# A change to a kernel

A Trainium2 kernel in raw Bass for eight cores. Each change is traced through the code before it is run; then its result is given, and at the end why.

## The inputs

From the reference program:

~~~python
kernel_name = 'mk_cond_resid_d4_seqx_r8_c6db6d'
~~~

The reference program's inputs, by name, type and shape, before any split over the cores:

~~~text
x: float32 [8, 128, 512]
itok_B_1_7: int32 [8]
itok_Bx16_0_63: int32 [8, 16]
itok_B_207_1644: int32 [8]
itok_B_0_2: int32 [8]
pos_BxS: int32 [8, 128]
itok_B_0_7: int32 [8]
mask_BxS_bf1: bool [8, 128]
L0_cond_weight: float32 [512, 512]
L0_cond_bias: float32 [512]
L0_cond_lora_a_weights: float32 [8, 16, 512]
L0_cond_lora_b_weights: float32 [8, 512, 16]
L0_cond_scaling_factors: float32 [8]
L1_cond_Wq: float32 [4096, 512]
L1_cond_Wk: float32 [1024, 512]
L1_cond_Wv: float32 [1024, 512]
L1_cond_Wo: float32 [512, 4096]
L1_cond_q_norm_w: float32 [128]
L1_cond_k_norm_w: float32 [128]
L1_cond_k_cache: float32 [64, 32, 8, 128]
L1_cond_v_cache: float32 [64, 32, 8, 128]
L2_cond_W: float32 [512, 512]
L2_cond_lora_A: float32 [5, 512, 32]
L2_cond_lora_B_w: float32 [512, 32]
L3_cond_wq: float32 [512, 4096]
L3_cond_wk: float32 [512, 1024]
L3_cond_wv: float32 [512, 1024]
L3_cond_wo: float32 [4096, 512]
L3_cond_aq: float32 [8, 512, 16]
L3_cond_bq: float32 [8, 16, 4096]
L3_cond_ak: float32 [8, 512, 16]
L3_cond_bk: float32 [8, 16, 1024]
L3_cond_av: float32 [8, 512, 16]
L3_cond_bv: float32 [8, 16, 1024]
L3_cond_ao: float32 [8, 4096, 16]
L3_cond_bo: float32 [8, 16, 512]
~~~

## The kernel

This version passes the check below. Parts that the changes do not touch are left out, as marked.

~~~python
from contextlib import ExitStack
import numpy as np
import concourse.bass as bass
from concourse import mybir
F32 = mybir.dt.float32
F32R = mybir.dt.float32r
I32 = mybir.dt.int32
U8 = mybir.dt.uint8
ALU = mybir.AluOpType
ACT = mybir.ActivationFunctionType
NCORES = 8
B, S, DM = 8, 128, 512
P = 128
CH = DM // P
HD = 128
HALF = HD // 2
G, HG = 8, 4
QW = HG * HD
KVW = 2 * HD
PW = QW + KVW
PAGES, PSIZE, NPP = 64, 32, 16
CACHE = NPP * PSIZE
CC = CACHE // P
KEYS = CACHE + S
# ... lines 25 to 28 left out
RANK0, RANK2, RANK3 = 16, 32, 16
OW = DM + RANK3
OH = OW // 2
BLOCK = 32
STACK = 3 * BLOCK
# ... lines 34 to 37 left out
FMAX = float(np.finfo(np.float32).max)
LORA_SCALING2 = 16 / 32
# ... lines 40 to 45 left out
W0_AT, WQKV1_AT, W2_AT, WQKV3_AT = 0, 1, 1 + G, 2 + G
IN_SLOTS, OUT_GROUPS = 8, 3
FIRST_SPLIT = WQKV1_AT + 2
ROW_A0, ROW_B0, ROW_A2, ROW_A3, ROW_BO3, ROW_KV = range(6)
N_ROWS = ROW_KV + CC * G // GPG
class Pair:
    def __init__(self, hi, lo):
        self.hi, self.lo = hi, lo
    def __getitem__(self, key):
        return Pair(self.hi[key], self.lo[key])
class AttentionSems:
    def __init__(self, sem, layer):
        self.q_done = sem(layer + "_q_done")
        self.kv_done = sem(layer + "_kv_done")
        self.q_sb = sem(layer + "_q_sb")
# ... lines 61 to 72 left out
        self.norm_done = sem(layer + "_norm_done")
        self.p_t = sem(layer + "_p_t")
        self.p_hi = sem(layer + "_p_hi")
        self.p_lo = sem(layer + "_p_lo")
        self.pv_done = sem(layer + "_pv_done")
        self.o_sb = sem(layer + "_o_sb")
        self.out_done = sem(layer + "_out_done")
class CachedSems(AttentionSems):
    def __init__(self, sem, layer):
# ... lines 82 to 89 left out
        self.vc_lo = sem(layer + "_vc_lo")
        self.summed = sem(layer + "_summed")
        self.scale_done = sem(layer + "_scale_done")
# ... lines 93 to 98 stand in the diff
        self.ao_sb = sem(layer + "_ao_sb")
class DenseSems:
    def __init__(self, sem, layer):
        self.a_in = sem(layer + "_a_in")
        self.a_hi = sem(layer + "_a_hi")
        self.a_split = sem(layer + "_a_split")
        self.b_in = sem(layer + "_b_in")
        self.low_done = sem(layer + "_low_done")
        self.low_sb = sem(layer + "_low_sb")
        self.sum_done = sem(layer + "_sum_done")
        self.x_added = sem(layer + "_x_added")
def build(nc, d, out):
    with ExitStack() as ctx:
        def sb(name, shape, dt=F32):
            return ctx.enter_context(nc.sbuf_tensor(name, shape, dt))
# ... lines 114 to 117 left out
        def sem(name):
            return ctx.enter_context(nc.semaphore(name))
        x = sb("x", [P, DM])
        xT = pair("xT", [P, CH, S])
        xT_f = sb("xT_f", [P, CH, S])
        w_in_st = sb("w_in_st", [P, IN_SLOTS, PW])
        w_in = pair("w_in", [P, 2, CH, PW])
        w_out = sb("w_out", [P, OUT_GROUPS, HG, OW])
# ... lines 126 to 132 left out
        probs = sb("probs", [P, HG, KEYS])
        pT = pair("pT", [P, 3, QW])
        qkv = sb("qkv", [P, PW])
# ... lines 136 to 161 left out
        a0 = sb("a0", [P, CH * RANK0])
        a2_st = sb("a2_st", [P, CH * RANK2])
        a2 = pair("a2", [P, CH * RANK2])
        a3_st = sb("a3_st", [P, CH * 3 * RANK3])
        a3 = pair("a3", [P, CH, 2 * BLOCK])
# ... lines 167 to 172 stand in the diff
        b3_st, b3_hi, b3_lo = (kv_st[:].rearrange("p t c w -> p (t c w)")[:, i * PW:(i + 1) * PW] for i in range(3))
        b3_all = Pair(b3_hi.bitcast(F32R), b3_lo.bitcast(F32R))
        ao_st = sb("ao_st", [P, G, HG * RANK3])
        o_low = sb("o_low", [P, RANK3])
        o_lowT = low[0:RANK3]
        warm = sb("warm", [P, 1])
        neg_half = sb("neg_half", [P, HG + 1])
        tp0, tp1, pq, po = ps("tp0"), ps("tp1"), ps("pq"), ps("po")
        sc = [ps("sc0", 1024), ps("sc1", 1024)]
        kcT_ps, qT_ps, kT_ps1, kT_ps3 = (sc[1][:, 512:1024], sc[1][:, 0:QW], sc[0][:, 512:512 + S],
                                         tp1[:, KVW:KVW + S])
        pkv = tp1[:, 0:KVW]
# ... lines 185 to 191 stand in the diff
            "small_in", "fixed_in", "x_in", "const_in", "attn_in"))
        bias_in, norms_in = sem("bias_in"), sem("norms_in")
        w_in_arrived = [sem(f"w_in_arrived{i}") for i in range(IN_SLOTS)]
        w_out_arrived = [[sem(f"w_out_arrived{i}_{h}") for h in range(HG)] for i in range(OUT_GROUPS)]
        w_in_hi, w_in_split = ([sem(f"{n}{c}") for c in range(CH)] for n in ("w_in_hi", "w_in_split"))
# ... lines 197 to 204 left out
        norms_made, a3_zeroed, a3_hi, a3_split = (sem(n) for n in (
            "norms_made", "a3_zeroed", "a3_hi", "a3_split"))
# ... lines 207 to 212 stand in the diff
        def out_arrived(m, h):
            return w_out_arrived[m % OUT_GROUPS][h], 16 * (m // OUT_GROUPS + 1)
        def in_width(n):
            return DM if n in (W0_AT, W2_AT) else PW
        def in_slot(n, c):
            k = n * CH + c
# ... lines 219 to 225 stand in the diff
                eng.wait_ge(A.kv_done, g + 1)
        def split_count(n):
            return n - FIRST_SPLIT + 1
        def wait_in_free(eng, n):
            if n - 2 >= FIRST_SPLIT:
                wait_multiplied(eng, n - 2)
        def in_hi(eng, copy, n, c):
            slot, arrived = in_slot(n, c)
            wait_in_free(eng, n)
            eng.wait_ge(w_in_arrived[slot], arrived)
            w = in_width(n)
            copy(w_in.hi[:, n % 2, c, 0:w], w_in_st[:, slot, 0:w]).then_inc(w_in_hi[c], 1)
        def in_lo(eng, ops, n, c):
            slot, _ = in_slot(n, c)
            eng.wait_ge(w_in_hi[c], split_count(n))
            w = in_width(n)
            ops.tensor_tensor(w_in.lo[:, n % 2, c, 0:w], w_in_st[:, slot, 0:w],
                              w_in.hi[:, n % 2, c, 0:w].bitcast(F32), ALU.subtract)\
               .then_inc(w_in_split[c], 1)
        def wait_out_free(eng, m, h):
            used = m - OUT_GROUPS
            if used >= 0:
                A, g = (A1, used) if used < G else (A3, used - G)
                eng.wait_ge(A.out_done, HG * g + h + 1)
        def three(outp, left, right, start, stop):
            nc.tensor.matmul(outp, left.hi, right.hi, start=start, stop=False)
            nc.tensor.matmul(outp, left.hi, right.lo, start=False, stop=False)
            return nc.tensor.matmul(outp, left.lo, right.hi, start=False, stop=stop)
        def normalise(ops, first, end):
            p = probs[:, first:end, :]
            r = recip[:, first:end].rearrange("p (h o) -> p h o", o=1).to_broadcast([P, end - first, KEYS])
# ... lines 257 to 262 stand in the diff
        def kv_arrived(g):
            return kv_in[(g // GPG) % 2], 16 * CC * (g // GPG // 2 + 1)
        block = ctx.enter_context(nc.Block())
        @block.sync
        def _(sp):
            def load_in(n):
                src = (d["w0"] if n == W0_AT else d["w2"] if n == W2_AT else
                       d["wqkv1"][n - WQKV1_AT] if n < W2_AT else d["wqkv3"][n - WQKV3_AT])
# ... lines 271 to 273 left out
                for c in range(CH):
                    slot, _ = in_slot(n, c)
                    if used >= FIRST_SPLIT:
                        sp.wait_ge(w_in_split[c], split_count(used))
                    sp.dma_start(w_in_st[:, slot, 0:in_width(n)], src[:, c]).then_inc(w_in_arrived[slot], 16)
            def load_out(m):
                src = d["wo1"][m] if m < G else d["wo3"][m - G]
                for h in range(HG):
                    wait_out_free(sp, m, h)
                    sp.dma_start(w_out[:, m % OUT_GROUPS, h, 0:DM], src[:, h]).then_inc(out_arrived(m, h)[0], 16)
            def place_b3(g):
                if g >= 2:
                    sp.wait_ge(A3.q_done, g - 1)
                    sp.wait_ge(A3.kv_done, g - 1)
                for i, part in enumerate((b3_lo, b3_hi, b3_hi)):
                    for below, lo, hi in ((0, 0, QW + HD), (RANK3, QW + HD, PW)):
                        at = i * BLOCK + below
                        sp.dma_start(b3[at:at + RANK3, g % 2, lo:hi].bitcast(F32),
                                     part[g * RANK3:(g + 1) * RANK3, lo:hi]).then_inc(b3_placed[g % 2], 16)
            sp.dma_start(small[:], d["small"]).then_inc(small_in, 16)
            load_in(W0_AT)
            sp.dma_start(b_dense[RANK0:RANK0 + 1, 0:DM], d["bias"]).then_inc(bias_in, 16)
            sp.dma_start(norm_w[:], d["norms"].to_broadcast([P, 4, HALF])).then_inc(norms_in, 16)
            sp.wait_ge(D0.a_in, 16)
            load_in(WQKV1_AT)
            load_in(WQKV1_AT + 1)
            sp.dma_start(b_dense[0:RANK2, 0:DM], d["b2"]).then_inc(D2.b_in, 16)
            sp.dma_start(attn_u8[:], d["attn"].to_broadcast([P, S])).then_inc(attn_in, 16)
# ... lines 302 to 319 left out
            for half in range(2):
                at = slice(half * DM // 2, (half + 1) * DM // 2)
                sp.wait_ge(x_final, half + 1)
                sp.dma_start(out[:, at], x[:, at]).then_inc(out_stored, 16)
            sp.wait_ge(out_stored, 32)
        @block.tensor
        def _(pe):
            def transposes(outs_ins):
                for o, i in outs_ins:
                    last = nc.tensor.matmul(o, i, ident[:], start=True, stop=True, is_transpose=True)
# ... lines 330 to 345 stand in the diff
                    if flips is not None:
                        pe.wait_ge(t_f, 2 * flips - 1 + c // 2)
                    pe.wait_ge(w_in_arrived[slot], arrived)
                    last = nc.tensor.matmul(bank, xT_f[:, c], w_in_st[:, slot, lo:hi], start=(c == 0),
                                            stop=stop and c == CH - 1)
                    if c == CH - 2 and between is not None:
                        between()
                return last
            def weigh(bank, n, lo, hi, stop, flips=None, between=None):
                for c in range(CH):
                    if flips is not None:
                        pe.wait_ge(t_hi, 2 * (flips - 2) - 1 + c // 2)
                    pe.wait_ge(w_in_split[c], split_count(n))
                    w = w_in[:, n % 2, c, lo:hi]
                    nc.tensor.matmul(bank, xT.hi[:, c], w.hi, start=(c == 0), stop=False)
                    nc.tensor.matmul(bank, xT.hi[:, c], w.lo, start=False, stop=False)
                if flips is not None:
                    pe.wait_ge(t_lo, 2 * (flips - 2))
                if between is not None:
                    between()
                for c in range(CH):
                    last = nc.tensor.matmul(bank, xT.lo[:, c], w_in.hi[:, n % 2, c, lo:hi],
                                            start=False, stop=stop and c == CH - 1)
                return last
            def dense0():
                def low_ranks():
                    pe.wait_ge(D0.a_in, 16)
                    for c in range(CH):
                        last = nc.tensor.matmul(tp1[0:RANK0, 0:S], a0[:, c * RANK0:(c + 1) * RANK0], xT_f[:, c],
                                                start=(c == 0), stop=(c == CH - 1))
                    last.then_inc(D0.low_done, 1)
                weigh_whole(dense_ps, W0_AT, 0, DM, False, 1, low_ranks)
                pe.wait_ge(D0.b_in, 16)
                pe.wait_ge(bias_in, 16)
                pe.wait_ge(half_made, 1)
                pe.wait_ge(D0.low_sb, 1)
                nc.tensor.matmul(dense_ps, low[0:RANK0 + 1], b_dense[0:RANK0 + 1, 0:DM], start=False, stop=True)\
                    .then_inc(D0.sum_done, 1)
                keep_warm(4)
# ... lines 385 to 400 stand in the diff
                def flip_cached(g):
                    pe.wait_ge(*kv_arrived(g))
# ... lines 403 to 420 left out
                def project_q(g):
                    if cached and g >= 2:
                        pe.wait_ge(A.o_sb, g - 1)
# ... lines 424 to 435 left out
                    last.then_inc(A.q_done, 1)
# ... lines 437 to 441 left out
                def flip_q(g):
                    pe.wait_ge(A.roped_done, 2 if cached and g == 0 else 2 * g + 1)
                    transposes([(qT_ps[:, h * P:(h + 1) * P], roped[:, h * HD:(h + 1) * HD])
                                for h in range(HG)]).then_inc(A.qk_t, 1)
                def flip_k(g):
                    pe.wait_ge(A.roped_done, 2 * g + 2)
                    if not cached:
                        pe.wait_ge(A.v_hi, g + 1)
                    transposes([(kT_ps, roped[:, QW:QW + HD])]).then_inc(A.qk_t, 1)
# ... lines 451 to 467 left out
                def project_out(g, heads):
                    banks = ((po[:], 0, DM),) if cached else ((po[:, 0:OH], 0, OH), (po2, OH, OW))
                    m = first_out + g
                    pe.wait_ge(A.o_sb, g + 1)
                    if not cached:
                        pe.wait_ge(A.ao_sb, g + 1)
                    for h in heads:
# ... lines 475 to 486 stand in the diff
                        if cached and g > 0:
                            pe.wait_ge(A.q_sb, min(g + 2, G))
                            pe.wait_ge(A.rope_a, min(g + 3, G + 1))
                        if cached:
                            pe.wait_ge(A.vc_lo, g + 1)
                        pe.wait_ge(A.v_lo, g + 1)
                    pe.wait_ge(A.p_lo, chunks * g + c + 1)
                    three(po[:] if cached and g == 0 else o_ps, v[:, g % 2, c if cached else CC], pT[:, c % 3], c == 0, c == chunks - 1)\
                        .then_inc(A.pv_done, 1)
                def step1(g):
# ... lines 497 to 515 left out
                    pe.wait_ge(A.norm_done, g + 1)
                    flip_p(g, 0)
                    if not last:
                        pe.wait_ge(A.kv_sb, g + 2)
                        pe.wait_ge(A.v_hi, g + 2)
                    flip_p(g, 1)
# ... lines 522 to 532 stand in the diff
                        flip_k(g + 1)
                    times_v(g, 3, NCH)
                    times_v(g, 4, NCH)
                    if last:
                        project_out(g - 1, [3])
                def step3(g):
                    last = g == G - 1
                    pe.wait_ge(A.qk_hi, 2 * g + 2)
# ... lines 541 to 567 stand in the diff
                    project_q(0)
                    keep_warm(16)
                else:
                    project_q(0)
                    project_kv(0)
                    keep_warm(6)
                flip_q(0)
                flip_k(0)
# ... lines 576 to 582 stand in the diff
            flip_x(None)
# ... lines 584 to 590 stand in the diff
            nc.tensor.matmul(tp0[0:RANK3, 0:S], o_low[:], ident[:], start=True, stop=True,
                             is_transpose=True).then_inc(final_t, 1)
            pe.wait_ge(bo_in, 16)
            pe.wait_ge(final_sb, 1)
            for half in range(2):
                at = slice(half * DM // 2, (half + 1) * DM // 2)
                nc.tensor.matmul((tp1, pq)[half][:, 0:DM // 2], o_lowT, b_dense[0:RANK3, at], start=True, stop=True)\
                    .then_inc(final_sum, 1)
        @block.scalar
        def _(act):
            def copy(o, i, **kw):
                return nc.scalar.activation(o, i, ACT.Copy, **kw)
            def flip_whole(n):
                for half in range(2):
                    act.wait_ge(t_done, 2 * n - 1 + half)
                    copy(xT_f[:, 2 * half:2 * half + 2], flipped[half]).then_inc(t_f, 1)
            def flip_hi(n):
                for half in range(2):
                    act.wait_ge(t_done, 2 * n - 1 + half)
                    copy(xT.hi[:, 2 * half:2 * half + 2], flipped[half]).then_inc(t_hi, 1)
            def low_of(D, rank, scale):
                act.wait_ge(D.low_done, 1)
                act.wait_ge(half_made, 1)
                copy(low[0:rank], tp1[0:rank, 0:S], scale=scale).then_inc(D.low_sb, 1)
            def take_kv(A, g):
                if g >= 1:
                    act.wait_ge(A.v_lo, g)
                act.wait_ge(A.kv_done, g + 1)
                copy(qkv[:, QW:PW], pkv).then_inc(A.kv_sb, 1)
                copy(v.hi[:, g % 2, CC, :], pkv[:, HD:KVW]).then_inc(A.v_hi, 1)
# ... lines 621 to 626 stand in the diff
            def values_hi(g):
                act.wait_ge(*kv_arrived(g))
                copy(v.hi[:, g % 2, 0:CC, :], kv_of(g, HD, HD)).then_inc(A1.vc_hi, 1)
            def take_flipped_q(A, g, q):
                act.wait_ge(A.qk_t, 2 * g + 1)
                copy(q, qT_ps).then_inc(A.qk_hi, 1)
            def take_flipped_k(A, g, k, kT_ps):
                act.wait_ge(A.qk_t, 2 * g + 2)
                copy(k, kT_ps).then_inc(A.qk_hi, 1)
            def exp(A, g, h, width):
                act.wait_ge(A.masked, HG * g + h + 1)
                p = probs[:, h, 0:width]
                nc.scalar.activation(p, p, ACT.Exp, bias=neg_max[:, h:h + 1], scale=-1.0,
# ... lines 640 to 646 stand in the diff
                        act.wait_ge(A1.recip_done, 2 * g + h // 2 + 1)
                    copy(probs[:, h, :], probs[:, h, :], scale=recip[:, h:h + 1]).then_inc(A1.scaled, 1)
            def step1(g):
                last = g == G - 1
                between = g > 0 and not last
                if between:
                    in_hi(act, copy, g + 3, 3)
# ... lines 654 to 687 left out
                act.wait_ge(A1.pv_done, NCH * g + NCH)
                copy(o_of(g), po[:] if g == 0 else o_ps1).then_inc(A1.o_sb, 1)
            def split_b3():
                act.wait_ge(b3_in, 16)
                copy(b3_all.hi, b3_st).then_inc(b3_hi_made, 1)
            def step3(g):
                last = g == G - 1
                for h in range(HG):
                    exp(A3, g, h, S)
                if 0 < g < G - 2:
# ... lines 698 to 710 stand in the diff
                if g + 3 < G:
                    in_hi(act, copy, WQKV3_AT + g + 3, 2)
                    in_hi(act, copy, WQKV3_AT + g + 3, 3)
                act.wait_ge(A3.pv_done, g + 1)
                copy(o_of(g), o_ps3).then_inc(A3.o_sb, 1)
            act.dma_start(fixed[:], d["fixed"]).then_inc(fixed_in, 16)
            act.dma_start(x[:], d["x"]).then_inc(x_in, 16)
            act.dma_start(freqs[:], d["freqs"].to_broadcast([P, 2, HALF])).then_inc(const_in, 16)
# ... lines 719 to 723 left out
            act.wait_ge(D0.b_in, 16)
# ... lines 725 to 729 left out
            copy(xT.hi[:], xT_f[:]).then_inc(x1_hi, 1)
            values_hi(0)
            take_q(A1, 0)
            take_flipped_q(A1, 0, qT.hi[:])
            take_flipped_k(A1, 0, kT.hi[:, CACHE:KEYS], kT_ps1)
# ... lines 735 to 744 stand in the diff
            act.wait_ge(low3_done, 1)
            copy(low3_hi_q_kv[:], low3_ps).then_inc(low3_hi, 1)
            act.wait_ge(low3_hi, 1)
            for m in range(2):
# ... lines 749 to 761 stand in the diff
            act.wait_ge(final_t, 1)
            copy(o_lowT, tp0[0:RANK3, 0:S]).then_inc(final_sb, 1)
        @block.vector
        def _(dve):
            vec = nc.vector
            count = [0]
            def link(ins):
                count[0] += 1
                ins.then_inc(dve_step, 1)
                dve.wait_ge(dve_step, count[0])
            def lo_part(dst, src, hi_sem, value, lo_sem):
                dve.wait_ge(hi_sem, value)
                vec.tensor_tensor(dst.lo, src, dst.hi.bitcast(F32), ALU.subtract).then_inc(lo_sem, 1)
            def flip_lo(n):
                for half in range(2):
                    lo_part(xT[:, 2 * half:2 * half + 2], flipped[half], t_hi, 2 * (n - 2) - 1 + half, t_lo)
            def split_a(D, st, dst):
                dve.wait_ge(D.a_in, 16)
                vec.tensor_copy(dst.hi[:], st[:]).then_inc(D.a_hi, 1)
                lo_part(dst[:], st[:], D.a_hi, 1, D.a_split)
            def add_to_x(bank, added):
# ... lines 783 to 788 stand in the diff
            def row_numbers():
                dve.wait_ge(small_in, 16)
                link(vec.tensor_copy(small_f[:], small[:]))
                dve.wait_ge(fixed_in, 16)
                r = small_f[:, 0:N_ROWS]
                link(vec.tensor_tensor(r, r, fixed[:, 0:N_ROWS], ALU.mult))
                link(vec.tensor_tensor(r, r, fixed[:, N_ROWS:2 * N_ROWS], ALU.add))
                vec.tensor_copy(rows[:], r).then_inc(rows_made, 1)
            def turns_of_angles():
                length, at = small_f[:, N_ROWS:N_ROWS + 1], small_f[:, N_ROWS + 1:N_ROWS + 2]
# ... lines 799 to 816 left out
            def tables():
# ... lines 818 to 820 left out
                for t_cos, k in ((cos_q, 0), (cos_k, 1)):
                    vec.tensor_tensor(t_cos[:, 0, 0:HALF], cos1, norm_w[:, 2 * k], ALU.mult)
                    ins = vec.tensor_tensor(t_cos[:, 0, HALF:HD], cos1, norm_w[:, 2 * k + 1], ALU.mult)
# ... lines 824 to 838 left out
            def keys_lo(g):
                lo_part(kT[:, 0:CACHE], kcT_ps, A1.kc_hi, g + 1, A1.kc_lo)
            def q_lo(g):
                lo_part(qT[:], qT_ps, A1.qk_hi, 2 * g + 1, A1.qk_lo)
# ... lines 843 to 849 stand in the diff
                                         table[:, :, lo:hi].to_broadcast([P, n, hi - lo]), ALU.mult)
            def norm_sums(g, heads=range(HG + 1)):
                dve.wait_ge(A1.q_sb, g + 1)
                for h in heads:
                    if h == HG:
                        dve.wait_ge(A1.kv_sb, g + 1)
                    head = qkv[:, h * HD:(h + 1) * HD]
                    again = head if h == HG else pq[:, h * HD:(h + 1) * HD]
                    vec.tensor_tensor_reduce(
                        out=rope_a[:, h * HD:(h + 1) * HD], in0=again, in1=head, scale=1.0 / HD, scalar=EPS,
                        op0=ALU.mult, op1=ALU.add, accum_out=sumsq[:, h:h + 1]).then_inc(A1.summed, 1)
            def norm_sum0(h, scratch):
                head = qkv[:, h * HD:(h + 1) * HD]
                vec.tensor_tensor_reduce(
                    out=scratch, in0=head, in1=head, scale=1.0 / HD, scalar=EPS,
                    op0=ALU.mult, op1=ALU.add, accum_out=sumsq[:, h:h + 1]).then_inc(A1.summed, 1)
            def rope_k0():
                dve.wait_ge(A1.kv_sb, 1)
                norm_sum0(HG, qT3[:, 0:HD])
                product(rope_a, 0, QW, cos_k, 0, HD, 1).then_inc(A1.rope_a, 1)
# ... lines 870 to 873 left out
            def rope_q0():
                dve.wait_ge(A1.q_sb, 1)
                product(rope_a, 0, 0, cos_q, 0, HD, HG)
                product(rope_b, 0, 0, sin_q, HALF, HD, HG).then_inc(A1.rope_a, 1)
                dve.wait_ge(A1.rope_a, 2)
                dve.wait_ge(A1.rope_b, 2)
                vec.tensor_tensor(roped[:, 0:QW], rope_a[:, 0:QW], rope_b[:, 0:QW], ALU.add).then_inc(A1.roped_done, 1)
                for h in range(HG):
                    norm_sum0(h, oT[:, h * HD:(h + 1) * HD])
            def rope1(g):
                dve.wait_ge(A1.summed, (HG + 1) * (g + 1))
                product(rope_a, 0, 0, cos_q, 0, HD, HG, pq)
                product(rope_a, 0, QW, cos_k, 0, HD, 1).then_inc(A1.rope_a, 1)
            def rope_sum1(g):
                dve.wait_ge(A1.rope_a, g + 2)
                dve.wait_ge(A1.rope_b, 2 * g + 2)
                vec.tensor_tensor(roped[:], rope_a[:], rope_b[:], ALU.add).then_inc(A1.roped_done, 1)
            def rope3(g, between=None):
                dve.wait_ge(A3.q_sb, g + 1)
                product(rope_a, 0, 0, cos_3, 0, HD, HG, pq)
                product(rope_b, 0, 0, sin_3, HALF, HD, HG, pq).then_inc(A3.rope_a, 1)
# ... lines 895 to 901 left out
                product(rope_a, 0, QW, cos_3, 0, HD, 1).then_inc(A3.rope_a, 1)
# ... lines 903 to 906 left out
            def least1(g, h):
                dve.wait_ge(A1.score_done, HG * g + h + 1)
                halves = lambda t: t.rearrange("p (t k) -> p t k", t=2)
                vec.tensor_tensor_reduce(
                    out=halves(probs[:, h, :]), in0=halves(sc[h % 2][:])[:, :, 0:KH], in1=halves(mask1[:]),
                    scale=rstd[:, g % 2, h:h + 1], scalar=FMAX, op0=ALU.add, op1=ALU.min,
                    accum_out=neg_max[:, h:h + 1]).then_inc(A1.masked, 1)
            def step1(g):
                last = g == G - 1
                dve.wait_ge(A1.scale_done, g + 1)
                least1(g, 0)
# ... lines 918 to 926 stand in the diff
                if g == 0:
                    in_lo(dve, vec, g + 3, 3)
# ... lines 929 to 931 left out
                normalise(vec, 3 if last else 2, HG).then_inc(A1.norm_done, 1)
# ... lines 933 to 948 left out
                if not last:
                    k_lo(g + 1)
                    if g > 0:
                        in_lo(dve, vec, g + 3, 3)
            def step3(g):
                last = g == G - 1
                dve.wait_ge(A3.score_done, g + 1)
                for h in range(HG):
                    vec.tensor_tensor_reduce(
# ... lines 958 to 965 stand in the diff
                p = probs[:, :, 0:S]
                vec.tensor_tensor(p, p, recip[:].rearrange("p (h o) -> p h o", o=1).to_broadcast([P, HG, S]),
# ... lines 968 to 973 stand in the diff
                if 0 < g < G - 2:
                    in_lo(dve, vec, WQKV3_AT + g + 2, 2)
                if g > 0:
                    p_lo(A3, g, 0, 1)
                if 0 < g < G - 2:
                    in_lo(dve, vec, WQKV3_AT + g + 2, 3)
# ... lines 980 to 995 left out
            dve.wait_ge(x1_hi, 1)
            vec.tensor_tensor(xT.lo[:], xT_f[:], xT.hi[:].bitcast(F32), ALU.subtract).then_inc(x1_lo, 1)
# ... lines 998 to 1012 stand in the diff
            dve.wait_ge(low3_hi, 1)
            for m in range(2):
                at = slice(m * BLOCK, (m + 1) * BLOCK)
                vec.tensor_tensor(low3[2 * BLOCK:STACK, m], low3_ps[at], low3_hi_q_kv[at].bitcast(F32),
                                  ALU.subtract).then_inc(low3_lo, 1)
# ... lines 1018 to 1024 left out
            dve.wait_ge(A3.out_done, HG * G)
            vec.tensor_copy(o_low[:], po2[:, DM - OH:OH]).then_inc(final_low, 1)
            vec.tensor_tensor(x[:, 0:OH], x[:, 0:OH], po[:, 0:OH], ALU.add)
            link(vec.tensor_tensor(x[:, OH:DM], x[:, OH:DM], po2[:, 0:DM - OH], ALU.add))
            for half in range(2):
                at = slice(half * DM // 2, (half + 1) * DM // 2)
                dve.wait_ge(final_sum, half + 1)
                vec.tensor_tensor(x[:, at], x[:, at], (tp1, pq)[half][:, 0:DM // 2], ALU.add).then_inc(x_final, 1)
        @block.gpsimd
        def _(pool):
# ... lines 1035 to 1041 left out
            def sines1():
# ... lines 1043 to 1045 left out
                for t_sin, k in ((sin_q, 0), (sin_k, 1)):
                    gp.tensor_tensor(t_sin[:, 0, 0:HALF], sin1, norm_n[:, k], ALU.mult)
                    ins = gp.tensor_tensor(t_sin[:, 0, HALF:HD], sin1, norm_w[:, 2 * k], ALU.mult)
                ins.then_inc(tables_made, 1)
            def tables3():
# ... lines 1051 to 1054 left out
                gp.tensor_copy(sin_3[:, 0, HALF:HD], sin3).then_inc(tables_made, 1)
            def split_values(g):
                pool.wait_ge(A1.vc_hi, g + 1)
                dst = v[:, g % 2, 0:CC, :]
                gp.tensor_tensor(dst.lo, kv_of(g, HD, HD), dst.hi.bitcast(F32), ALU.subtract).then_inc(A1.vc_lo, 1)
            def split_v(A, g):
                pool.wait_ge(A.v_hi, g + 1)
                dst = v[:, g % 2, CC, :]
                gp.tensor_tensor(dst.lo, qkv[:, QW + HD:PW], dst.hi.bitcast(F32), ALU.subtract).then_inc(A.v_lo, 1)
# ... lines 1064 to 1068 left out
            def rope0():
                pool.wait_ge(A1.kv_sb, 1)
                rope_part(QW, 1, sin_k, 0, HALF)
                rope_part(QW, 1, sin_k, HALF, HD).then_inc(A1.rope_b, 1)
# ... lines 1073 to 1079 left out
                pool.wait_ge(A1.q_sb, 1)
                rope_part(0, HG, sin_q, 0, HALF).then_inc(A1.rope_b, 1)
                pool.wait_ge(A1.summed, HG + 1)
                gp.tensor_tensor(rstd[:, 0, 0:HG], sumsq[:, 0:HG], neg_half[:, 0:HG], ALU.pow).then_inc(A1.scale_done, 1)
            def rope1(g):
                pool.wait_ge(A1.q_sb, g + 1)
                for at, n, sin in ((0, HG, sin_q), (QW, 1, sin_k)):
# ... lines 1087 to 1089 left out
                    rope_part(at, n, sin, HALF, HD).then_inc(A1.rope_b, 1)
                pool.wait_ge(A1.summed, (HG + 1) * (g + 1))
                gp.tensor_tensor(rstd[:, g % 2, :], sumsq[:], neg_half[:], ALU.pow).then_inc(A1.scale_done, 1)
                if g > 1:
                    pool.wait_ge(A1.rope_b, 2 * g + 2)
                    pool.wait_ge(A1.rope_a, g + 2)
                    gp.tensor_tensor(roped[:], rope_a[:], rope_b[:], ALU.add).then_inc(A1.roped_done, 1)
# ... lines 1097 to 1100 left out
            def rope3(g):
                pool.wait_ge(A3.q_sb, g + 1)
                rope_part(0, HG, sin_3, 0, HALF).then_inc(A3.rope_b, 1)
                pool.wait_ge(A3.kv_sb, g + 1)
                rope_part(QW, 1, sin_3, 0, HALF)
                rope_part(QW, 1, sin_3, HALF, HD).then_inc(A3.rope_b, 1)
# ... lines 1107 to 1128 left out
            def split_b3():
                pool.wait_ge(b3_hi_made, 1)
                gp.tensor_tensor(b3_all.lo, b3_st, b3_hi, ALU.subtract).then_inc(b3_split, 1)
            def place_ao(g):
                used = g - OUT_GROUPS
                if used >= 0:
                    pool.wait_ge(A3.out_done, HG * (used + 1))
# ... lines 1136 to 1148 left out
            def split_a3():
# ... lines 1150 to 1153 left out
                for to, at in places:
                    gp.tensor_copy(a3.hi[:, :, to], src[:, :, at]).then_inc(a3_hi, 1)
# ... lines 1156 to 1169 left out
            gather(a0[:], d["a0"], ROW_A0).then_inc(D0.a_in, 16)
            gather(b_dense[0:RANK0], d["b0"], ROW_B0, RANK0).then_inc(D0.b_in, 16)
# ... lines 1172 to 1182 left out
            for g in range(G):
                step1(g)
                if g == 4:
                    gather(a2_st[:], d["a2"], ROW_A2).then_inc(D2.a_in, 16)
                    gather(a3_st[:], d["a3"], ROW_A3).then_inc(a3_in, 16)
                if g == 5:
# ... lines 1189 to 1191 left out
                    gp.affine_select(out=mask3[:], in_=mask3[:], compare_op=ALU.is_ge, fill=0.0, base=0,
                                     pattern=[[-1, S]], channel_multiplier=1).then_inc(mask3_made, 1)
                if g == 7:
                    split_a3()
            split_b3()
            pool.wait_ge(ao_in, 16)
# ... lines 1198 to 1204 stand in the diff
            pool.wait_ge(tables_made, 2)
            rope3(0)
            split_v(A3, 0)
            for c in range(2):
                in_lo(pool, gp, WQKV3_AT + 2, c)
            for g in range(G):
                step3(g)
def kernel(**inputs):
# ... lines 1213 to 1225 left out
    half = np.arange(HALF, dtype=np.float32)
# ... lines 1227 to 1234 left out
    for t in range(G // GPG):
        at = slice(ROW_KV + t * CC, ROW_KV + (t + 1) * CC)
# ... lines 1237 to 1289 left out
~~~

## The check

Each version is built for the chip and then run in the instruction-level simulator with its race detector on. The run must end, and the outputs must be finite and agree with the reference within bounds. A version can fail by a data race, a semaphore race, a deadlock, NaN or inf, wrong values, a read of memory that it has not written, or a refusal by the build. The simulator fills memory that was never written with NaN and refuses most reads of bytes that still belong to an earlier tile.

## Change 1, to the kernel above

~~~diff
--- before.py
+++ after.py
@@ -93,6 +93,7 @@
         self.scaled = sem(layer + "_scaled")
         self.pool_scaled = sem(layer + "_pool_scaled")
         self.x_added = sem(layer + "_x_added")
+        self.last_half = sem(layer + "_last_half")
 class AdaptedSems(AttentionSems):
     def __init__(self, sem, layer):
         super().__init__(sem, layer)
@@ -167,6 +168,8 @@
         b_dense = sb("b_dense", [RANK2, DM + 1])
         lora_scale = b_dense[0:RANK0, DM:DM + 1]
         low = sb("low", [RANK2, S])
+        low2 = sb("low2", [STACK, S], F32R)
+        b2 = sb("b2", [STACK, DM], F32R)
         low3_hi_q_kv = sb("low3_hi_q_kv", [2 * BLOCK, S], F32R)
         low3 = sb("low3", [STACK, 2, S], F32R)
         b3 = sb("b3", [STACK, 2, PW], F32R)
@@ -185,7 +188,10 @@
         o_ps1, o_ps3 = pq[:], sc[1][:, 512:1024]
         po2 = sc[0][:, 512:512 + OH]
         pT_ps = [tp0[:], tp1[:], sc[0][:, 0:512], tp0[:], tp1[:]]
+        pT_last = pT_ps[0:3] + [sc[1][:, 0:512], sc[1][:, 512:1024]]
         dense_ps = sc[0][:, 0:DM]
+        last_ps, dense2_ps = ([t[:, at:at + DM // 2] for at in (0, 512)] for t in (sc[1], sc[0]))
+        low2_ps = pq[0:RANK2, 0:S]
         low3_ps = tp0[0:2 * BLOCK, 0:S]
         flipped = [bank[:, 0:2 * S].rearrange("p (c s) -> p c s", c=2) for bank in (tp0, tp1)]
         small_in, fixed_in, x_in, const_in, attn_in = (sem(n) for n in (
@@ -207,6 +213,8 @@
         t_done, t_f, t_hi, t_lo = sem("t_done"), sem("t_f"), sem("t_hi"), sem("t_lo")
         x1_hi, x1_lo = sem("x1_hi"), sem("x1_lo")
         low3_done, low3_hi, low3_lo = sem("low3_done"), sem("low3_hi"), sem("low3_lo")
+        b2_scaled, b2_hi, b2_split, low2_hi, low2_lo = (sem(n) for n in (
+            "b2_scaled", "b2_hi", "b2_split", "low2_hi", "low2_lo"))
         final_low, final_t, final_sb, final_sum, x_final, out_stored = (sem(n) for n in (
             "final_low", "final_t", "final_sb", "final_sum", "x_final", "out_stored"))
         D0, A1, D2, A3 = DenseSems(sem, "d0"), CachedSems(sem, "a1"), DenseSems(sem, "d2"), AdaptedSems(sem, "a3")
@@ -219,7 +227,7 @@
             return k % IN_SLOTS, 16 * (k // IN_SLOTS + 1)
         def wait_multiplied(eng, n):
             if n in (W0_AT, W2_AT):
-                eng.wait_ge((D0 if n == W0_AT else D2).sum_done, 1)
+                eng.wait_ge((D0 if n == W0_AT else D2).sum_done, 1 if n == W0_AT else 2)
             else:
                 A, g = (A1, n - WQKV1_AT) if n < W2_AT else (A3, n - WQKV3_AT)
                 eng.wait_ge(A.q_done, g + 1)
@@ -257,6 +265,8 @@
             return ops.tensor_tensor(p, p, r, ALU.mult)
         def o_of(g):
             return roped[:, 0:QW] if g == G - 1 else oT[:]
+        def flipped_p(cached, g, c):
+            return (pT_last if cached and g == G - 1 else pT_ps)[c]
         def kv_of(g, at, width):
             lo = (g % GPG) * KVW + at
             return kv_st[:, (g // GPG) % 2, :, lo:lo + width]
@@ -330,16 +340,14 @@
                 return last
             def keep_warm(n):
                 transposes([(po[:, 0:P], ident[:])] * n)
+            def flip_half(half, added):
+                if added is not None:
+                    pe.wait_ge(added, half + 1)
+                transposes([(flipped[half][:, i], x[:, (2 * half + i) * P:(2 * half + i + 1) * P])
+                            for i in range(2)]).then_inc(t_done, 1)
             def flip_x(added):
                 for half in range(2):
-                    if added is not None:
-                        pe.wait_ge(added, half + 1)
-                    transposes([(flipped[half][:, i], x[:, (2 * half + i) * P:(2 * half + i + 1) * P])
-                                for i in range(2)]).then_inc(t_done, 1)
-            def low_rank(bank, a, cols, last_of):
-                for c in range(CH):
-                    last = three(bank, a[:, cols(c)], xT[:, c], c == 0, c == CH - 1)
-                last.then_inc(last_of, 1)
+                    flip_half(half, added)
             def weigh_whole(bank, n, lo, hi, stop, flips=None, between=None):
                 for c in range(CH):
                     slot, arrived = in_slot(n, c)
@@ -385,16 +393,47 @@
                 flip_x(D0.x_added)
                 keep_warm(5)
             def dense2():
-                def low_ranks():
-                    pe.wait_ge(D2.a_split, 1)
-                    low_rank(tp1[0:RANK2, 0:S], a2, lambda c: slice(c * RANK2, (c + 1) * RANK2), D2.low_done)
-                weigh(dense_ps, W2_AT, 0, DM, False, 3, low_ranks)
-                pe.wait_ge(D2.b_in, 16)
-                pe.wait_ge(D2.low_sb, 1)
-                nc.tensor.matmul(dense_ps, low[0:RANK2], b_dense[0:RANK2, 0:DM], start=False, stop=True)\
-                    .then_inc(D2.sum_done, 1)
+                halves = [slice(0, DM // 2), slice(DM // 2, DM)]
+                def of_hi(c, half):
+                    w = w_in[:, W2_AT % 2, c, halves[half]]
+                    nc.tensor.matmul(dense2_ps[half], xT.hi[:, c], w.hi, start=(c == 0), stop=False)
+                    nc.tensor.matmul(dense2_ps[half], xT.hi[:, c], w.lo, start=False, stop=False)
+                def of_lo(half):
+                    for c in range(CH):
+                        nc.tensor.matmul(dense2_ps[half], xT.lo[:, c], w_in.hi[:, W2_AT % 2, c, halves[half]],
+                                         start=False, stop=False)
+                def low_rank(c):
+                    return three(low2_ps, a2[:, c * RANK2:(c + 1) * RANK2], xT[:, c], c == 0, c == CH - 1)
+                pe.wait_ge(t_hi, 1)
+                for c in range(2):
+                    pe.wait_ge(w_in_split[c], split_count(W2_AT))
+                    for half in range(2):
+                        of_hi(c, half)
+                flip_half(1, A1.x_added)
+                pe.wait_ge(D2.a_split, 1)
+                pe.wait_ge(t_lo, 1)
+                for c in range(2):
+                    low_rank(c)
+                pe.wait_ge(t_hi, 2)
+                for c in range(2, CH):
+                    pe.wait_ge(w_in_split[c], split_count(W2_AT))
+                    of_hi(c, 0)
+                pe.wait_ge(t_lo, 2)
+                for c in range(2, CH):
+                    last = low_rank(c)
+                last.then_inc(D2.low_done, 1)
+                for c in range(2, CH):
+                    of_hi(c, 1)
+                for half in range(2):
+                    of_lo(half)
+                    if half == 0:
+                        pe.wait_ge(b2_hi, 2)
+                        pe.wait_ge(b2_split, 1)
+                        pe.wait_ge(low2_hi, 2)
+                        pe.wait_ge(low2_lo, 1)
+                    nc.tensor.matmul(dense2_ps[half], low2[:], b2[:, halves[half]], start=False, stop=True)\
+                        .then_inc(D2.sum_done, 1)
                 flip_x(D2.x_added)
-                keep_warm(5)
             def attention(A, cached):
                 first_in, first_out = (WQKV1_AT, 0) if cached else (WQKV3_AT, G)
                 o_ps, kT_ps = (o_ps1, kT_ps1) if cached else (o_ps3, kT_ps3)
@@ -475,12 +514,28 @@
                         pe.wait_ge(*out_arrived(m, h))
                         for bank, lo, hi in banks:
                             last = nc.tensor.matmul(bank, o_of(g)[:, h * HD:(h + 1) * HD], w_out[:, m % OUT_GROUPS, h, lo:hi],
-                                                    start=(g == 0 and h == 0), stop=(g == G - 1 and h == HG - 1))
+                                                    start=(g == 0 and h == 0),
+                                                    stop=(g == (G - 2 if cached else G - 1) and h == HG - 1))
                         last.then_inc(A.out_done, 1)
+                def project_last():
+                    g = G - 1
+                    pe.wait_ge(A.o_sb, G)
+                    for half in range(2):
+                        at = slice(half * DM // 2, (half + 1) * DM // 2)
+                        for h in range(HG):
+                            pe.wait_ge(*out_arrived(g, h))
+                            last = nc.tensor.matmul(last_ps[half], o_of(g)[:, h * HD:(h + 1) * HD],
+                                                    w_out[:, g % OUT_GROUPS, h, at], start=(h == 0), stop=(h == HG - 1))
+                            if half == 1:
+                                last.then_inc(A.out_done, 1)
+                            elif h == HG - 1:
+                                last.then_inc(A.last_half, 1)
+                            if half == 1 and h == 1:
+                                flip_half(0, A.x_added)
                 def flip_p(g, c):
-                    if c >= 3:
+                    if c >= 3 and g < G - 1:
                         pe.wait_ge(A.p_lo, NCH * g + c - 2)
-                    transposes([(pT_ps[c][:, h * P:(h + 1) * P], probs[:, h, c * P:(c + 1) * P])
+                    transposes([(flipped_p(cached, g, c)[:, h * P:(h + 1) * P], probs[:, h, c * P:(c + 1) * P])
                                 for h in range(HG)]).then_inc(A.p_t, 1)
                 def times_v(g, c, chunks):
                     if c == 0:
@@ -522,11 +577,15 @@
                     if g >= 1 and not last:
                         project_out(g - 1, [3])
                     flip_p(g, 2)
+                    if last:
+                        flip_p(g, 3)
+                        flip_p(g, 4)
                     times_v(g, 0, NCH)
-                    flip_p(g, 3)
+                    if not last:
+                        flip_p(g, 3)
                     times_v(g, 1, NCH)
-                    flip_p(g, 4)
                     if not last:
+                        flip_p(g, 4)
                         flip_q(g + 1)
                     times_v(g, 2, NCH)
                     if not last:
@@ -541,27 +600,19 @@
                     scores(g, range(HG))
                     if not last:
                         project_q(g + 1)
-                    if g == 0:
-                        pe.wait_ge(A.norm_done, g + 1)
-                        flip_p(g, 0)
-                    if not last:
                         project_kv(g + 1)
                     if g >= 1:
                         project_out(g - 1, [0, 1])
-                    if g > 0:
-                        pe.wait_ge(A.norm_done, g + 1)
-                        flip_p(g, 0)
+                    pe.wait_ge(A.norm_done, g + 1)
+                    flip_p(g, 0)
                     if not last:
                         flip_q(g + 1)
-                        if g > 0:
-                            flip_k(g + 1)
+                        flip_k(g + 1)
                     if g > 0:
                         project_out(g - 1, [2] if last else [2, 3])
                     times_v(g, 0, 1)
                     if last:
                         project_out(g - 1, [3])
-                    if g == 0:
-                        flip_k(g + 1)
                 if cached:
                     project_kv(0)
                     flip_cached(0)
@@ -576,7 +627,10 @@
                 keep_warm(12 if cached else 4)
                 for g in range(G):
                     (step1 if cached else step3)(g)
-                project_out(G - 1, range(HG))
+                if cached:
+                    project_last()
+                else:
+                    project_out(G - 1, range(HG))
             pe.wait_ge(ident_made, 2)
             keep_warm(14)
             pe.wait_ge(x_in, 16)
@@ -584,7 +638,6 @@
             keep_warm(24)
             dense0()
             attention(A1, True)
-            flip_x(A1.x_added)
             dense2()
             attention(A3, False)
             pe.wait_ge(final_low, 1)
@@ -621,6 +674,17 @@
             def take_q(A, g):
                 act.wait_ge(A.q_done, g + 1)
                 copy(qkv[:, 0:QW], pq[:]).then_inc(A.q_sb, 1)
+            def take_q3(g):
+                act.wait_ge(A3.q_done, g + 1)
+                second = lambda t: t[:, 0:QW].rearrange("p (h e) -> p h e", e=HD)[:, :, HALF:HD]
+                copy(second(qkv), second(pq)).then_inc(A3.q_sb, 1)
+            def split_b2():
+                act.wait_ge(D2.b_in, 16)
+                copy(b_dense[0:RANK2, 0:DM], b_dense[0:RANK2, 0:DM], scale=LORA_SCALING2).then_inc(b2_scaled, 1)
+                act.wait_ge(b2_scaled, 1)
+                copy(b2[0:RANK2], b_dense[0:RANK2, 0:DM]).then_inc(b2_hi, 1)
+                act.wait_ge(b2_hi, 1)
+                copy(b2[RANK2:2 * RANK2], b2[0:RANK2].bitcast(F32)).then_inc(b2_hi, 1)
             def keys_hi(g):
                 act.wait_ge(A1.kc_t, g + 1)
                 copy(kT.hi[:, 0:CACHE], kcT_ps).then_inc(A1.kc_hi, 1)
@@ -640,7 +704,9 @@
                                      accum_out=denom[:, h:h + 1]).then_inc(A.exp_done, 1)
             def p_hi(A, g, c, chunks):
                 act.wait_ge(A.p_t, chunks * g + c + 1)
-                copy(pT.hi[:, c % 3, :], pT_ps[c]).then_inc(A.p_hi, 1)
+                if A is A1 and g == G - 1 and c >= 3:
+                    act.wait_ge(A.pv_done, chunks * g + c - 2)
+                copy(pT.hi[:, c % 3, :], flipped_p(A is A1, g, c)).then_inc(A.p_hi, 1)
             def scale_heads(g, heads):
                 for h in heads:
                     if h % 2 == 0:
@@ -698,13 +764,9 @@
                     for c in range(2):
                         in_hi(act, copy, WQKV3_AT + g + 2, c)
                 if not last:
-                    take_q(A3, g + 1)
-                if g == 0:
-                    p_hi(A3, g, 0, 1)
-                if not last:
+                    take_q3(g + 1)
                     take_kv(A3, g + 1)
-                if g > 0:
-                    p_hi(A3, g, 0, 1)
+                p_hi(A3, g, 0, 1)
                 if not last:
                     take_flipped_q(A3, g + 1, qT3[:])
                     take_flipped_k(A3, g + 1, kT3[:], kT_ps3)
@@ -735,10 +797,15 @@
             in_hi(act, copy, WQKV1_AT + 2, 2)
             for g in range(G):
                 step1(g)
+                if g == 2:
+                    split_b2()
             for c in range(CH):
                 in_hi(act, copy, WQKV3_AT, c)
             flip_hi(3)
-            low_of(D2, RANK2, LORA_SCALING2)
+            act.wait_ge(D2.low_done, 1)
+            copy(low2[0:RANK2], low2_ps).then_inc(low2_hi, 1)
+            act.wait_ge(low2_hi, 1)
+            copy(low2[2 * RANK2:STACK], low2[0:RANK2].bitcast(F32)).then_inc(low2_hi, 1)
             flip_hi(4)
             for c in range(2):
                 in_hi(act, copy, WQKV3_AT + 1, c)
@@ -749,13 +816,13 @@
                 hi = low3_hi_q_kv[m * BLOCK:(m + 1) * BLOCK].bitcast(F32)
                 for part in range(2):
                     copy(low3[part * BLOCK:(part + 1) * BLOCK, m], hi).then_inc(low3_hi, 1)
-            take_q(A3, 0)
+            take_q3(0)
             take_kv(A3, 0)
-            for c in range(2, CH):
+            for c in range(2):
                 in_hi(act, copy, WQKV3_AT + 2, c)
             take_flipped_q(A3, 0, qT3[:])
             take_flipped_k(A3, 0, kT3[:], kT_ps3)
-            for c in range(2):
+            for c in range(2, CH):
                 in_hi(act, copy, WQKV3_AT + 2, c)
             for g in range(G):
                 step3(g)
@@ -783,6 +850,11 @@
                 for half in range(2):
                     at = slice(half * DM // 2, (half + 1) * DM // 2)
                     vec.tensor_tensor(x[:, at], x[:, at], bank[:, at], ALU.add).then_inc(added, 1)
+            def add_halves(banks, sums, added):
+                for half, (made, value) in enumerate(sums):
+                    at = slice(half * DM // 2, (half + 1) * DM // 2)
+                    dve.wait_ge(made, value)
+                    vec.tensor_tensor(x[:, at], x[:, at], banks[half], ALU.add).then_inc(added, 1)
             def add_sum(D):
                 dve.wait_ge(D.sum_done, 1)
                 add_to_x(dense_ps, D.x_added)
@@ -843,7 +915,7 @@
             def k_lo(g):
                 lo_part(kT[:, CACHE:KEYS], kT_ps1, A1.qk_hi, 2 * g + 2, A1.qk_lo)
             def p_lo(A, g, c, chunks):
-                lo_part(pT[:, c % 3, :], pT_ps[c], A.p_hi, chunks * g + c + 1, A.p_lo)
+                lo_part(pT[:, c % 3, :], flipped_p(A is A1, g, c), A.p_hi, chunks * g + c + 1, A.p_lo)
             def product(dst, src, at, table, lo, hi, n, whole=qkv):
                 view = lambda t, a: t[:, at:at + n * HD].rearrange("p (h e) -> p h e", e=HD)[:, :, a:a + hi - lo]
                 return vec.tensor_tensor(view(dst, lo), view(whole, src),
@@ -918,9 +990,12 @@
                 least1(g, 1)
                 if g == 0:
                     in_lo(dve, vec, g + 3, 2)
+                if last:
+                    least1(g, 2)
                 dve.wait_ge(A1.exp_done, HG * g + 2)
                 vec.reciprocal(recip[:, 0:2], denom[:, 0:2]).then_inc(A1.recip_done, 1)
-                least1(g, 2)
+                if not last:
+                    least1(g, 2)
                 least1(g, 3)
                 if 0 < g and not last:
                     in_lo(dve, vec, g + 3, 2)
@@ -958,8 +1033,6 @@
                         out=probs[:, h, 0:S], in0=sc[0][:, h * S:(h + 1) * S], in1=mask3[:], scale=-SCALE,
                         scalar=FMAX, op0=ALU.add, op1=ALU.min, accum_out=neg_max[:, h:h + 1])\
                        .then_inc(A3.masked, 1)
-                if g == 0:
-                    in_lo(dve, vec, WQKV3_AT + 2, 2)
                 dve.wait_ge(A3.exp_done, HG * g + HG)
                 vec.reciprocal(recip[:], denom[:]).then_inc(A3.recip_done, 1)
                 dve.wait_ge(A3.recip_done, g + 1)
@@ -968,6 +1041,7 @@
                                   ALU.mult).then_inc(A3.norm_done, 1)
                 if g == 0:
                     rope3(g + 1, lambda: p_lo(A3, g, 0, 1))
+                    in_lo(dve, vec, WQKV3_AT + 2, 2)
                     in_lo(dve, vec, WQKV3_AT + 2, 3)
                 elif not last:
                     rope3(g + 1)
@@ -998,15 +1072,24 @@
             token_mask()
             for g in range(G):
                 step1(g)
-            split_a(D2, a2_st, a2)
-            dve.wait_ge(A1.out_done, HG * G)
-            add_to_x(po[:], A1.x_added)
+                if g == 2:
+                    dve.wait_ge(b2_hi, 1)
+                    vec.tensor_tensor(b2[2 * RANK2:STACK], b_dense[0:RANK2, 0:DM], b2[0:RANK2].bitcast(F32),
+                                      ALU.subtract).then_inc(b2_split, 1)
+                if g == G - 2:
+                    split_a(D2, a2_st, a2)
+            dve.wait_ge(A1.out_done, HG * (G - 1))
+            link(vec.tensor_tensor(x[:], x[:], po[:], ALU.add))
+            add_halves(last_ps, ((A1.last_half, 1), (A1.out_done, HG * G)), A1.x_added)
             flip_lo(3)
             for c in range(2, CH):
                 in_lo(dve, vec, WQKV3_AT, c)
+            dve.wait_ge(low2_hi, 1)
+            vec.tensor_tensor(low2[RANK2:2 * RANK2], low2_ps, low2[0:RANK2].bitcast(F32), ALU.subtract)\
+               .then_inc(low2_lo, 1)
+            add_halves(dense2_ps, ((D2.sum_done, 1), (D2.sum_done, 2)), D2.x_added)
             dve.wait_ge(mask3_made, 2)
             vec.tensor_scalar(mask3[:], mask3[:], -1.0, FMAX, ALU.add, ALU.mult).then_inc(mask3_made, 1)
-            add_sum(D2)
             flip_lo(4)
             for c in range(2, CH):
                 in_hi(dve, vec.tensor_copy, WQKV3_AT + 1, c)
@@ -1198,7 +1281,7 @@
             place_ao(0)
             for c in range(2):
                 in_lo(pool, gp, WQKV3_AT, c)
-            pool.wait_ge(D2.sum_done, 1)
+            pool.wait_ge(b2_split, 1)
             gather(b_dense[0:RANK3, 0:DM], d["bo3"], ROW_BO3, RANK3).then_inc(bo_in, 16)
             for c in range(2):
                 in_lo(pool, gp, WQKV3_AT + 1, c)
~~~

### Trace

1. Hunks in order:
 - New semaphores `last_half`, `b2_*`, `low2_*`.
 - New SBUF `low2` [96,128] and `b2` [96,512].
 - PSUM views: `pT_last` (chunks 3 and 4 in the two banks of `sc[1]`), `last_ps` (`sc[1]` at 0 and 512), `dense2_ps` (`sc[0]` at 0 and 512), `low2_ps` in `pq`.
 - `wait_multiplied` for W2 becomes `sum_done` 2.
 - `flip_half` is split out and the outer `low_rank` removed.
 - `dense2` is rewritten in halves.
 - The last A1 projection moves to `project_last`.
 - The last A1 step does flips 3, 4 early. A3 step 0 is reordered.
 - ACT gets `take_q3`, `split_b2`, a wait in `p_hi` and the low2 copies.
 - DVE gets `add_halves`, the `b2` and `low2` low parts, an earlier `split_a`, and reordered `least1` and `in_lo`.
 - Pool's gather of `bo3` waits `b2_split`.

2. Early flips, g=7, NCH=5. Chunks 3 and 4 now land in `sc[1]`. That tensor held the scores of heads 1 and 3, read by `least1(7,1)` and `least1(7,3)`. DVE increments `norm_done` after them, and PE waits `A.norm_done, g + 1` before `flip_p(7,0)`. No g+1 query transpose occupies `sc[1]`, since `flip_q(g + 1)` stays under `if not last`. The banks are free.

3. Does `pT.hi[:, c % 3]` lose chunk 0 when chunk 3 arrives? ACT waits `pv_done` at 35+3-2=36, and `times_v(7,0)` makes the count 36. Chunk 4 waits 37. DVE's `p_lo` follows `p_hi`, so the low slot is covered too. PE does not close a cycle: `times_v(7,0)` needs `p_lo` 36, made from `p_hi` of chunk 0, which has no new wait. Earlier steps keep `c >= 3 and g < G - 1`.

4. DVE now runs `least1(7,2)` before the reciprocal. It needs `score_done` 31. Head 2 reuses `sc[0]`, whose head 0 was already consumed by `least1(7,0)`. It writes probs head 2 and neg_max column 2, not the recip inputs. The PE score waits are left out, but no printed line makes scores depend on `recip_done`.

5. `project_last`. PE has passed `p_lo` 40 through `times_v(7,4)`, so both readers of `sc[1]` are finished, and `o_sb` 8 covers `roped`. Half 0 runs four heads with start at h=0 and stop at h=3, then `last_half` 1. Half 1 uses the other bank and increments `out_done` to 29..32. A w_out reload for head h waits 28+h+1, reached only after both halves read that head.

6. PE stops for `flip_half(0, A.x_added)` after half 1, h=1. Can DVE supply 1? It waits `out_done` 28, which `project_out(6,[3])` completes, adds `po` under `link`, then waits `last_half` 1 and increments. None of that needs heads 2 or 3 of half 1. PE's open accumulation is in `sc[1]` bank 1 while DVE reads bank 0, and the transpose clears only tp0's bits (zero region is one bank, per the Trainium skill's PSUM page). `po` is closed by the moved stop at g=6, and the next writer is behind `D2.x_added`.

7. `t_done` count: initial flip 1,2; after D0 3,4; this flip 5; half 1 gives 6; D2 gives 7,8. ACT `flip_hi(3)` waits 5 and 6, `flip_hi(4)` 7 and 8. Match.

8. `dense2`. `t_hi` 1 precedes c=0,1; half 1 is flipped into tp1 after `x_added` 2. DVE gives x_added 2 after `out_done` 32, already issued by PE, so there is no cycle. `low_rank(0..1)` waits `t_lo` 1, and 2..3 wait `t_hi` 2 and `t_lo` 2. Each dense half has its own bank with start only at c=0. `low2_ps` starts in `pq`, whose attention output was copied before `o_sb` 8. `sc[0]` was last read by `p_lo(7,2)`, before.

9. Stack algebra: low2 rows are hi, lo, hi; b2 rows are hi, hi, lo. The sum is hi·hi + lo·hi + hi·lo. The 0.5 scale moved from low to `b_dense` once. All 96 rows are written: ACT rows 0:32 and 64:96 of low2, DVE 32:64; ACT 0:64 of b2, DVE 64:96. PE waits `b2_hi` 2, `b2_split` 1, `low2_hi` 2, `low2_lo` 1. Both inputs of each DVE subtract start at partition 0, so the quadrant hazard on the skill's VectorE page does not arise.

10. ACT and DVE on the `pq` bank: ACT's second low2 copy reads SBUF only, and DVE reads `low2_ps` after `low2_hi` 1. No collision. A3's projection into `pq` follows PE's `low2_lo` wait.

11. `b_dense` is scaled in place on ACT with `b2_scaled` waited before the reread. DVE reads it after `b2_hi` 1. The Pool gather over rows 0:16 waits `b2_split`, which follows both reads; PE no longer reads b2 from `b_dense`. The D2 load was issued long before, and `D2.b_in` is waited.

12. W2 occupies w_in slot 9%2=1, and n=11 overwrites it. `wait_multiplied` asks for 2, given after half 1's last matmul. Pool's lo writes follow through `w_in_hi`. `add_halves` takes bank 0 at `sum_done` 1 while PE writes bank 1, then bank 1 at 2.

13. `split_a` after step 6 waits the gather made after Pool's step 4, with DVE's step 6 already past. PE waits `a_split`.

14. `take_q3` copies only columns 64:128 of each head. DVE's `rope3` reads `pq` for both query products. Pool's one query part, dst 0:HALF, should take the opposite half, 64:128: the rotation DVE mirrors with dst HALF from source 0. The body of `rope_part` is left out, but the rotation fixes its source half.

15. A3 step 0. PE: project_q(1), project_kv(1), flip_p(0), flip_q(1), flip_k(1), times_v(0). ACT: take_q3(1), take_kv(1), p_hi(0). `take_kv` waits `v_lo` 1 from Pool's `split_v` and `kv_done` 2, independent of p. DVE makes `norm_done` before `rope3(1)`, whose `p_lo` callback waits `p_hi` 1. PE issued flip_p(0) before needing `roped_done` 4. Nothing cycles. `project_kv(1)` overwrites tp1 after k was taken (`qk_hi` 2); `flip_k(1)` waits `v_hi` 2.

16. `in_hi` for n=12 does c=0,1 before the flipped takes and c=2,3 after. Pool's `in_lo` uses 0,1, and DVE's uses 2,3 after `rope3(1)`. Each has one increment and one reader, and project_q(2) comes a step later.

17. The outer `low_rank` is gone. A caller in the left-out A3 projection lines cannot be seen, so this is not charged. The SBUF growth is 2.5 KiB per partition, and the total cannot be formed.

18. No fault is found. The riskiest access is DVE's read of `last_ps[0]` in the middle of PE's second half. It is closed by `last_half` 1 and the separate bank. The other close one is the pT slot reuse, closed by `pv_done` 36 and 37. The forecast is a pass, with the unseen lines of steps 4 and 17 as the remaining doubt.

Verdict before the run: it passes the check (chance of passing: 82 in 100).

### Result

The version passed the check. It also gave the right result on a Trainium2 chip.

## Why change 1 passed

A near version failed with a data race:

~~~text
RaceCondition: Single-core race (core 0)
WRITE(pT_hi) without proper synchronization with prior op READ(pT_hi) which is DVE instruction #296, but this WRITE is only synchronized with DVE instructions through #295.
Prior Instruction I-3382 : DVE TensorTensor wait:S[a1_p_hi]>=36 out=[dt.float32r@pT_lo_set:[[1536, 128], [1, 512]]] in=[dt.float32@tp0_set:[[512, 128], [1, 512]], dt.float32@pT_hi_set:[[1536, 128], [1, 512]]] op=AluOpType.subtract  update:S[a1_p_lo]++1
Current Instruction I-2638 : ACT Activation wait:S[a1_p_t]>=39 out=[dt.float32r@pT_hi_set:[[1536, 128], [1, 512]]] in=[dt.float32@sc1_set:[[1024, 128], [1, 512]], 0, 1, 0] func=ActivationFunctionType.Copy  update:S[a1_p_hi]++1
~~~

From that version to this one:

~~~diff
--- before.py
+++ after.py
@@ -705,4 +705,6 @@
             def p_hi(A, g, c, chunks):
                 act.wait_ge(A.p_t, chunks * g + c + 1)
+                if A is A1 and g == G - 1 and c >= 3:
+                    act.wait_ge(A.pv_done, chunks * g + c - 2)
                 copy(pT.hi[:, c % 3, :], flipped_p(A is A1, g, c)).then_inc(A.p_hi, 1)
             def scale_heads(g, heads):
~~~

The weakest place is the reuse of `pT.hi[:, c % 3]` at g=7. Chunks 0 and 3 share slot 0, and chunks 1 and 4 share slot 1. In the other steps PE holds the flips of chunks 3 and 4 with `pe.wait_ge(A.p_lo, NCH * g + c - 2)`. The change limits that wait to `g < G - 1` and issues both flips before `times_v(g, 0, NCH)`. `p_t` can therefore reach 39 while slot 0 is still in use.

The near version shows this. ACT's copy, waiting only `a1_p_t` >= 39 and reading `sc1`, writes `pT_hi`. Nothing orders it behind DVE's subtract of chunk 0 (`a1_p_hi` >= 36), which reads the same slot.

The added `act.wait_ge(A.pv_done, chunks * g + c - 2)` asks for 36 before chunk 3. PE increments to 36 in `times_v(7,0)`, which itself waits `p_lo` 36. The count thus covers both DVE's read and PE's reads of slot 0. Chunk 4 waits 37 in the same way; its race without the line is likely from the code, though no message names it.

The rule comes from the message and the code: a writer on another engine must wait for a count that follows the last readers. The wait closes no cycle, because chunk 0's own copy has no new wait. The flips' destinations, the two banks of `sc[1]`, are free once `norm_done` 8 has followed the score reads.

The trace in hindsight. The forecast was right. Step 3 decided it: it found that chunk 3 reuses chunk 0's slot, recounted 35+3-2=36, and closed it by `pv_done` behind `p_lo` 36. The near version failed at exactly that pair. Step 18 put `last_ps[0]` first and named this reuse second. Step 14 rested on the left-out body of `rope_part`, step 4 on left-out score waits, and step 17 on left-out projection lines. The simulator pass settles these doubts for the checker; the separate chip run gave the right result.

To carry over. When transposes are issued earlier by giving them fresh PSUM banks and dropping their wait, check the SBUF slots (`c % 3`) that their copies still share: the copy needs a wait on a count that follows every reader of the old chunk, here `pv_done`, which stands behind `p_lo`.
